# A change to a kernel

A Trainium2 kernel in raw Bass. Each change is traced through the code before it is run; then its result is given, and at the end why.

## The inputs

From the reference program:

~~~python
kernel_name = 'mk_decoder_preln_d2_seqx_r4_d52c7d'
~~~

The reference program's inputs, by name, type and shape:

~~~text
x: float32 [2, 1024, 256]
ctx_1024: float32 [2, 64, 256]
L0_attn_Wq: float32 [256, 1024]
L0_attn_Wkv: float32 [256, 2048]
L0_attn_Wo: float32 [1024, 256]
L0_attn_bo: float32 [256]
L0_attn_rel_emb: float32 [32, 16]
L0_xattn_Wq: float32 [256, 512]
L0_xattn_Wk: float32 [256, 512]
L0_xattn_Wv: float32 [256, 512]
L0_xattn_Wo: float32 [512, 256]
L0_xattn_bo: float32 [256]
L0_ffn_norm_weight: float32 [256]
L0_ffn_gate_weight: bfloat16 [8, 256]
L0_ffn_gate_bias: bfloat16 [8]
L0_ffn_mlp1_weight: bfloat16 [8, 512, 256]
L0_ffn_mlp1_bias: bfloat16 [8, 512]
L0_ffn_mlp2_weight: bfloat16 [8, 256, 256]
L0_ffn_mlp2_bias: bfloat16 [8, 256]
L1_attn_la_wqs: float32 [16, 256, 64]
L1_attn_la_wks: float32 [16, 256, 64]
L1_attn_la_wvs: float32 [16, 256, 64]
L1_attn_la_pw: float32 [1024, 256]
L1_attn_la_pb: float32 [256]
L1_attn_la_g: float32 [256]
L1_attn_la_b: float32 [256]
L1_attn_lf_w1: float32 [256, 1024]
L1_attn_lf_b1: float32 [1024]
L1_attn_lf_w2: float32 [1024, 256]
L1_attn_lf_b2: float32 [256]
L1_attn_lf_g: float32 [256]
L1_attn_lf_b: float32 [256]
L1_attn_sa_wqs: float32 [16, 256, 64]
L1_attn_sa_wks: float32 [16, 256, 64]
L1_attn_sa_wvs: float32 [16, 256, 64]
L1_attn_sa_pw: float32 [1024, 256]
L1_attn_sa_pb: float32 [256]
L1_attn_sa_g: float32 [256]
L1_attn_sa_b: float32 [256]
L1_attn_pf_w1: float32 [256, 1024]
L1_attn_pf_b1: float32 [1024]
L1_attn_pf_w2: float32 [1024, 256]
L1_attn_pf_b2: float32 [256]
L1_attn_pf_g: float32 [256]
L1_attn_pf_b: float32 [256]
L1_xattn_W_qa: float32 [8, 256, 256]
L1_xattn_b_qa: float32 [8, 256]
L1_xattn_W_ka: float32 [8, 256, 256]
L1_xattn_b_ka: float32 [8, 256]
L1_xattn_W_va: float32 [8, 256, 256]
L1_xattn_b_va: float32 [8, 256]
L1_xattn_W_qt: float32 [8, 256, 256]
L1_xattn_b_qt: float32 [8, 256]
L1_xattn_W_kt: float32 [8, 256, 256]
L1_xattn_b_kt: float32 [8, 256]
L1_xattn_W_vt: float32 [8, 256, 256]
L1_xattn_b_vt: float32 [8, 256]
L1_xattn_W_o: float32 [8, 256, 256]
L1_xattn_b_o: float32 [8, 256]
L1_xattn_W_ffn: float32 [8, 256, 256]
L1_xattn_b_ffn: float32 [8, 256]
L1_xattn_gamma: float32 [8, 256]
L1_xattn_beta: float32 [8, 256]
L1_xattn_gating_factor: float32 [8]
L1_ffn_Wg: float32 [256, 8]
L1_ffn_A: float32 [8, 256, 16]
L1_ffn_B: float32 [8, 16, 256]
~~~

## The kernel

This version passes the check below. Parts that the changes do not touch are left out, as marked.

~~~python
import math
from contextlib import ExitStack
import numpy as np
import concourse.bass as bass
from concourse import mybir
F32 = mybir.dt.float32
F32R = mybir.dt.float32r
BF16 = mybir.dt.bfloat16
ALU = mybir.AluOpType
ACT = mybir.ActivationFunctionType
AX = mybir.AxisListType
P = 128
D = 256
KC = D // P
B, T = 2, 1024
N = B * T
CH = 512
# ... lines 18 to 20 left out
CP = PT * P
NP = N // CP
BP = T // CP
EPS = 1e-5
H0, DH = 16, 64
HP = H0 // 2
NKEY = 64
XH, WIN = 8, 4
WK = NKEY // WIN
E0, I0 = 8, 256
LIMIT, ALPHA = 7.0, 1.702
SEG = 32
FF = 1024
EH, EHD = 8, 32
# ... lines 35 to 38 left out
FILL = 16
ROUTED = E0 * N + (E0 - 1) * CP
FILLS = -(-ROUTED // P // FILL)
class Signals:
    def __init__(self, nc, phase):
        self.nc, self.phase, self.made, self.ctx = nc, phase, {}, ExitStack()
    def __call__(self, name):
        if name not in self.made:
            self.made[name] = self.ctx.enter_context(self.nc.semaphore(f"{self.phase}_{name}"))
# ... lines 48 to 56 left out
class Banks:
    def __init__(self, sig, banks, units):
        self.sig, self.banks, self.units = sig, banks, units
        self.at = {u: i for i, u in enumerate(units)}
    def __call__(self, stage, n):
        return self.banks[self.at[stage, n] % len(self.banks)]
    def take(self, pe, stage, n):
        i = self.at[stage, n]
        if i >= len(self.banks):
            holder, m = self.units[i - len(self.banks)]
            pe.wait_ge(self.sig(f"{holder}_out"), m + 1)
        return self(stage, n)
class Turns:
    def __init__(self, psum):
        self.psum, self.count, self.unit, self.holder, self.taken = psum, 0, {}, {}, {}
    def add(self, sig, units, banks):
        for stage, n in units:
            bank = min(banks, key=lambda b: self.taken.get(b, -1))
            self.unit[sig.phase, stage, n] = bank, self.holder.get(bank)
            self.holder[bank] = sig, stage, n
            self.taken[bank] = self.count
            self.count += 1
    def of(self, sig):
        return TurnsOf(self, sig)
class TurnsOf:
    def __init__(self, turns, sig):
        self.turns, self.sig = turns, sig
    def __call__(self, stage, n):
        return self.turns.psum[:, self.turns.unit[self.sig.phase, stage, n][0], :]
    def take(self, pe, stage, n):
        held = self.turns.unit[self.sig.phase, stage, n][1]
        if held:
            sig, holder, m = held
            pe.wait_ge(sig(f"{holder}_out"), m + 1)
        return self(stage, n)
# ... lines 92 to 102 left out
def norm_buffers(sb, name, tiles=PT):
# ... lines 104 to 106 left out
    tiles = st.shape[1]
# ... lines 108 to 117 left out
    tiles = rs.shape[1]
# ... lines 119 to 134 left out
def part_columns(pe, sig, banks, stage, n, rows, ident, dt=F32):
    bank = banks.take(pe, stage, n)
    if dt != F32:
        bank = bank.bitcast(dt)
    for k in range(KC):
        for t in range(PT):
            last = pe.transpose(bank[:, (k * PT + t) * P:(k * PT + t + 1) * P], rows[:, t, k * P:(k + 1) * P], ident[:, :])
    last.then_inc(sig(f"{stage}_ps"), 1)
def part_projected(pe, sig, banks, stage, s, weight, cols, count):
    for u in range(count // 2):
        bank = banks.take(pe, stage, s * (count // 2) + u)
# ... lines 146 to 151 left out
def part_rows(pe, sig, banks, stage, n, cols, weight, pieces, width=D):
    bank = banks.take(pe, stage, n)
# ... lines 154 to 160 left out
def split_projected(pe, sig, banks, stage, s, weight, cols, count, parts=None):
    terms = passes(KC)
    for u in parts or range(count // 2):
        bank = banks.take(pe, stage, s * (count // 2) + u)
# ... lines 165 to 170 left out
def split_rows(pe, sig, banks, stage, n, cols, weight, pieces):
    terms = passes(pieces)
    bank = banks.take(pe, stage, n)
# ... lines 174 to 178 left out
def prepare(nc, A, S, K, psum, hT, raw, W):
    ident, identb, mhalf = K["ident"], K["identb"], K["mhalf"]
    with ExitStack() as ctx:
        sig = Signals(nc, "s")
# ... lines 183 to 187 left out
        ctxT, pe_, hc = sb("ctxT", [P, KC, P]), sb("pe", [P, KC, NKEY]), sb("hc", [P, KC, P])
# ... lines 189 to 197 left out
        ek = sb("ek", [P, B, 2, KC, 4 * NKEY])
        ev = sb("ev", [P, B, D])
# ... lines 200 to 205 left out
        with nc.Block() as block:
            @block.sync
            def _(sp):
# ... lines 209 to 213 left out
                sp.dma_start(S["ek"].rearrange("b p n -> p b n"),
                             ek[:, :, :, :, :].rearrange("p b s m k -> p b (s m k)")).then_inc(sig("st"), 16)
                sp.wait_ge(sig("ev_out"), 1)
                sp.dma_start(S["ev"].rearrange("b p n -> p b n"), ev[:, :, :]).then_inc(sig("st"), 16)
# ... lines 218 to 224 left out
            def _(g):
# ... lines 226 to 233 left out
                for b in range(B):
                    g.tensor_tensor(hc[:, :, b * NKEY:(b + 1) * NKEY], ctxT[:, :, b * NKEY:(b + 1) * NKEY],
# ... lines 236 to 238 left out
                g.memset(ek[:, :, :, :, :], 0.0).then_inc(sig("zeroed"), 1)
                rstd(3)
            @block.scalar
            def _(a):
# ... lines 243 to 262 left out
                for hd in range(2):
                    for hp in range(4):
                        keys = psum[hd * DH:(hd + 1) * DH, 4, hp * P:(hp + 1) * P].rearrange("p (w k) -> p w k", k=WK)
                        last = a.activation(kb[hd * DH:(hd + 1) * DH, :, hp, hd * WK:(hd + 1) * WK], keys, ACT.Copy)
# ... lines 267 to 281 left out
            def _(pe):
# ... lines 283 to 307 left out
                for s in range(2):
                    for b in range(B):
                        for k in range(KC):
                            last = pe.matmul(psum[s * NKEY:(s + 1) * NKEY, 0, b * D:(b + 1) * D],
                                             ctxT[:, k, b * NKEY:(b + 1) * NKEY], wev[:, s, k, :],
# ... lines 313 to 349 left out
            def _(v):
# ... lines 351 to 361 left out
                for hd in range(2):
                    for hp in range(4):
                        vals = psum[hd * DH:(hd + 1) * DH, 5, hp * P:(hp + 1) * P].rearrange("p (w k) -> p w k", k=WK)
                        last = v.tensor_copy(vb[hd * DH:(hd + 1) * DH, :, hp, hd * WK:(hd + 1) * WK], vals)
# ... lines 366 to 368 left out
                chain(v.tensor_scalar(gate[:, :], gate[:, :], EHD ** -0.5, None, ALU.mult))
                for s in range(2):
                    v.wait_ge(sig("ek_ps"), s + 1)
                    for m in range(KC):
# ... lines 373 to 377 left out
                        chain(v.tensor_scalar(t1[:, i, :], t1[:, i, :], gate[:, 0:1] if s else EHD ** -0.5, None, ALU.mult))
                    for hd in range(4):
                        rows = slice(hd * EHD, (hd + 1) * EHD)
                        for b in range(B):
                            last = v.tensor_copy(ek[rows, b, s, :, hd * NKEY:(hd + 1) * NKEY],
                                                 t1[rows, 2 * s:2 * s + 2, b * NKEY:(b + 1) * NKEY])
                        last.then_inc(sig("ek_out"), 1)
                v.wait_ge(sig("ev_ps"), 1)
                v.tensor_tensor(ev[:, :, :], psum[:, 0, :].rearrange("p (b n) -> p b n", b=B),
# ... lines 387 to 392 left out
                for u, (c, k) in enumerate(units):
                    v.wait_ge(sig("hT_hi"), u + 1)
                    cols = slice(c * CH, (c + 1) * CH)
                    v.tensor_tensor(hT[1][:, k, cols], psum[:, empty[u][0], :], hT[0][:, k, cols].bitcast(F32), ALU.subtract)
        return [sig]
def self_attention(nc, A, S, K, psum, early):
    ident = K["ident"]
    with ExitStack() as ctx:
# ... lines 401 to 408 left out
        KT = T // P
        GQ = 2 * P
        strip = sb("strip", [P, 2, 2, STRIP])
        QH, QL, KH, KL = (sb(n, [P, B, T], F32R, lies) for n, lies in (("QH", 32), ("QL", 32), ("KH", 96), ("KL", 96)))
        V = sb("V", [P, B, KT, P])
# ... lines 414 to 416 left out
        pT = sb("pT", [P, 2, 2, KT, GQ])
        o = sb("o", [P, 2, GQ])
        blocks = [(pair, b) for pair in range(HP) for b in range(B)]
        tiles = [(pair, b, qt) for pair, b in blocks for qt in range(KT)]
        NI, NG = len(tiles), len(tiles) // 2
        parts = [("k", 0), ("k", 1), ("q", 0), ("q", 1)] + [("v", c) for c in range(KT // 2)]
        NU = len(parts)
# ... lines 424 to 430 left out
        def probs(st, j):
            n, hl = st // 2, st % 2
            qt = tiles[n][2]
            return pT[:, n // 2 % 2, hl, 4 * j:4 * j + 4, (qt % 2) * P:(qt % 2 + 1) * P]
        sig = Signals(nc, "a")
# ... lines 436 to 438 left out
        with nc.Block() as block:
            @block.sync
            def _(sp):
# ... lines 442 to 452 left out
                for g in range(NG):
# ... lines 454 to 462 left out
                    if NG // 2 <= g < NG // 2 + FILLS:
                        i = g - NG // 2
                        sp.wait_ge(early["have"]("fill"), 1)
                        rows = slice(i * FILL, min((i + 1) * FILL, ROUTED // P))
                        part = S["xs"].rearrange("(p n) d -> p n d", p=P)[:, rows, :].rearrange("p n d -> p (n d)")
# ... lines 468 to 470 left out
                    if g == NG - 7:
                        sp.wait_ge(sig(f"st{(g - 1) % 2}"), 16 * ((g - 1) // 2 + 1))
                        load_rows(sp, early["have"], 0, early["rows"])
# ... lines 474 to 480 left out
            def _(pe):
                def scores(n):
# ... lines 483 to 487 left out
                    q = slice(qt * P, (qt + 1) * P)
                    for c in range(2):
                        k = slice(c * CH, (c + 1) * CH)
                        for i, (qq, kk) in enumerate(((QH, KH), (QL, KH), (QH, KL))):
                            for hl in range(2):
                                rows = slice(hl * DH, (hl + 1) * DH)
                                last = pe.matmul(scores_banks(hl)[:, c, :], qq[rows, b, q], kk[rows, b, k],
# ... lines 495 to 507 left out
                def values(g, half):
# ... lines 509 to 515 left out
                    for kt in range(half * KT // 2, (half + 1) * KT // 2):
                        for hl in range(2):
                            rows = slice(hl * DH, (hl + 1) * DH)
                            last = pe.matmul(bank_o[rows, 0:GQ], V[:, b, kt, rows], pT[:, g % 2, hl, kt, :],
# ... lines 520 to 522 left out
                def project(u):
# ... lines 524 to 530 left out
                    tok = slice(b * T + c * CH, b * T + (c + 1) * CH)
                    if what in "qk":
                        col = slice(0, P) if what == "q" else slice(P, 2 * P)
                        for i, (ws, hs, k) in enumerate(terms):
                            last = pe.matmul(bank, W[:, ws, k, col], hT[hs][:, k, tok], start=i == 0, stop=i == len(terms) - 1)
                    else:
                        for t in range(2):
                            tile = slice(b * T + (2 * c + t) * P, b * T + (2 * c + t + 1) * P)
# ... lines 539 to 635 left out
            def _(v):
# ... lines 637 to 656 left out
                def project(u):
# ... lines 658 to 660 left out
                    if what == "k":
                        tok = slice(c * CH, (c + 1) * CH)
                        last = v.tensor_tensor(KL[:, b, tok], bank, KH[:, b, tok].bitcast(F32), ALU.subtract)
                    elif what == "q":
                        tok = slice((1 - c) * CH, (2 - c) * CH)
                        last = v.scalar_tensor_tensor(QL[:, b, tok], bank[:, ::-1], -DH ** -0.5, QH[:, b, tok].bitcast(F32),
                                                      ALU.mult, ALU.subtract)
                    else:
                        rows = V[:, b, 2 * c:2 * c + 2, :]
                        last = v.tensor_tensor(rows, rows, bank.rearrange("p (t s n) -> p t s n", t=2, s=2)[:, :, 1, :], ALU.add)
# ... lines 671 to 702 left out
def load_rows(sp, have, s, rows):
    for dst, src in rows:
        sp.dma_start(dst, src).then_inc(have(f"rows{s}"), 16)
# ... lines 706 to 708 left out
def mixture_rows(A, S, slots, s):
    oT, x, wkeys, wvals = slots[s % 2]
    tok = slice(s * CP, (s + 1) * CP)
    return [(oT[:, :, :], S["oT"][:, :, tok].rearrange("h p n -> p h n")),
            (x[:, :, :], A["x"][tok, :].rearrange("(t p) d -> p t d", p=P)),
# ... lines 714 to 726 left out
def mixture_early(nc, ctx, A, S):
# ... lines 728 to 738 left out
    early["rows"] = mixture_rows(A, S, [early["slot"]], 0)
# ... lines 740 to 748 left out
class OneBank:
    def __init__(self, bank):
        self.bank = bank
    def __call__(self, stage, n):
        return self.bank
    def take(self, pe, stage, n):
        return self.bank
CROSSED = (2 * KC * FF + 3 * HP * CP + 2 * H0 * SEG + 2 * PT * D) * 4 + 2 * LINE
def mixture_places(at, made):
# ... lines 758 to 768 left out
    pT = made("pT", [P, CP], F32, at)
    at = max(at + CP * 4, crossed + CROSSED)
    return {"x1": x1, "h": h, "hT": hT, "pr": pr, "pT": pT, "end": at}
def part_scores(pe, sig, banks, s, cols, wkeys):
    bank = banks.take(pe, "bs", s)
# ... lines 774 to 778 left out
def first_mixture_tile(nc, A, K, bank, early, sb, past, projected):
    ident, mhalf = K["ident"], K["mhalf"]
    sig, have = early["sig"], early["have"]
    banks = OneBank(bank)
    at = early["end"]
    where = early["places"] = mixture_places(at, lambda name, shape, dt, at: nc.alloc_sbuf_tensor_at(f"b_{name}", shape, dt, offset=at))
    x1, h, hT, pr, pT = (where[n] for n in ("x1", "h", "hT", "pr", "pT"))
# ... lines 786 to 807 left out
    def scalar(a, k):
# ... lines 809 to 814 left out
        elif k == 5:
            a.wait_ge(sig("bp_ps"), 1)
            a.activation(pT[:, :], bank[:, 0:CP], ACT.Copy).then_inc(sig("bp_out"), 1)
# ... lines 818 to 854 left out
def cross_and_mixture(nc, ctx, A, S, K, psum, early, old):
    ident, identb, mhalf, rev = K["ident"], K["identb"], K["mhalf"], K["rev"]
    sig, have = early["sig"], early["have"]
# ... lines 858 to 874 left out
    h, hT, pr, pT = (places[n] for n in ("h", "hT", "pr", "pT"))
# ... lines 876 to 910 left out
    best, at = sb("best", [P, PT, E0]), sb("at", [P, PT, E0], mybir.dt.uint32)
    place, gap, ratio = sb("place", [P, NP, 2, PT]), sb("gap", [P, PT]), sb("ratio", [P, PT])
# ... lines 913 to 922 left out
    NU = (N * 2 - E0) // CP + E0
    upto, full, limit = sb("upto", [P, E0, E0]), sb("full", [P, E0, E0]), sb("limit", [P, E0])
    turn_i, turn = sb("turn_i", [P, NU], mybir.dt.int32), sb("turn", [P, NU])
    tiles, ends, skipped = sb("tiles", [P, E0]), sb("ends", [P, E0]), sb("skipped", [P, E0])
# ... lines 927 to 931 left out
    def order(r):
        a, b, c = r, r - 1, r - 2
        every = [("ay", a + 1), ("mT", c), ("mg", c), ("bT", a), ("bp", b), ("by", b), ("bs", a), ("mr", c), ("ay_rest", a + 1)]
        if r == 0:
            every = [("ay", 1), ("ay_rest", 1)]
        if r == NP + 1:
            every += [("mc", 0), ("br", 0)]
        return [(stage, s) for stage, s in every if 0 <= s < NP and not (s == 0 and stage in ("bT", "bp", "bs"))]
    every_round = range(NP + 2)
    turns = Turns(psum)
    following = Signals(nc, "g")
    for r in every_round:
        for stage, s in order(r):
            if stage != "ay_rest":
                turns.add(sig, [(stage, s)], range(8))
    ahead = 2
    every_unit = range(-ahead - 1, NU)
    for i in every_unit:
        if i + ahead + 1 < NU:
            turns.add(sig, [("xt", i + ahead + 1)], range(8))
        if 0 <= i + ahead < NU:
            turns.add(sig, [("ug", i + ahead)], range(8))
            turns.add(sig, [("ul", i + ahead)], range(8))
        if i >= 0:
            turns.add(sig, [("m2", i)], range(8))
    turns.add(following, [("dT", 0)] + [("dq", u) for u in range(4)] + [("dk", u) for u in range(4)], range(8))
    banks = turns.of(sig)
    def loaded(eng, s):
        if s < 2:
            eng.wait_ge(have(f"rows{s}"), 16 * 4)
        else:
            eng.wait_ge(sig(f"lx{s % 3}"), 16 * 2 * ((s - 2) // 3 + 1))
    def loaded_context(eng, s):
        if s < 2:
            eng.wait_ge(have(f"rows{s}"), 16 * 4)
# ... lines 967 to 970 left out
    def sync(sp, then):
        def fetch(s):
            tok = slice(s * CP, (s + 1) * CP)
# ... lines 974 to 976 left out
            sp.dma_start(oT[:, :, :], S["oT"][:, :, tok].rearrange("h p n -> p h n")).then_inc(sig(f"lx{s % 3}"), 16)
            sp.dma_start(x[:, :, :], A["x"][tok, :].rearrange("(t p) d -> p t d", p=P)).then_inc(sig(f"lx{s % 3}"), 16)
# ... lines 979 to 983 left out
        def store(s):
            r = s % 2
            rows = then["rows"][:, s, :, :] if s < 2 else x3[:, r, :, :]
            sp.wait_ge(sig("x3"), s + 1)
            sp.dma_start(S["x3"][s * CP:(s + 1) * CP, :].rearrange("(t p) d -> p t d", p=P),
                         rows).then_inc(sig(f"st{r}"), 16)
            grid = S["x3p"].rearrange("(b i s t l) d -> b s l i t d", b=B, i=SEG, s=BP, t=PT)
            for l in range(P // SEG):
                sp.dma_start(grid[s // BP, s % BP, l, :, :, :],
                             rows[l * SEG:(l + 1) * SEG, :, :]).then_inc(sig(f"st{r}"), 16)
# ... lines 994 to 1029 left out
    def tensor(pe, then):
# ... lines 1031 to 1036 left out
        def attention(stage, s):
            if stage == "ay":
                loaded(pe, s)
                pe.wait_ge(have("wo"), 16)
                banks.take(pe, "ay", s)
# ... lines 1042 to 1051 left out
            elif stage == "bp":
                pe.wait_ge(sig("b_probs"), s + 1)
                bank = banks.take(pe, "bp", s)
# ... lines 1055 to 1058 left out
            elif stage == "by":
                loaded_context(pe, s)
                pe.wait_ge(sig("bp_out"), s + 1)
                bank = banks.take(pe, "by", s)
                for t in range(PT):
                    last = pe.matmul(bank[:, t * D:(t + 1) * D], pT[:, t * P:(t + 1) * P], wvals[s % 3][:, :], start=True, stop=True)
                last.then_inc(sig("by_ps"), 1)
        def routing(stage, s):
            if stage == "br":
                pe.wait_ge(sig("made"), 9)
                pe.transpose(banks.take(pe, "br", 0)[0:NB, 0:P], b1l[:, :], ident[:, :]).then_inc(sig("br_ps"), 1)
# ... lines 1070 to 1072 left out
            elif stage == "mg":
                pe.wait_ge(sig("mT_out"), s + 1)
                pe.wait_ge(have("gate"), 16 * 3)
                bank = banks.take(pe, "mg", s)
# ... lines 1077 to 1081 left out
            elif stage == "mr":
# ... lines 1083 to 1086 left out
                bank = banks.take(pe, "mr", s)
# ... lines 1088 to 1095 left out
            elif stage == "mc":
                pe.wait_ge(sig("m_seen"), NP)
                pe.matmul(banks.take(pe, "mc", 0)[:, 0:E0], ones[:, :], seen[:, NP, :], start=True, stop=True).then_inc(sig("mc_ps"), 1)
# ... lines 1099 to 1108 left out
        def up(j):
            e = expert[j]
            pe.wait_ge(sig("xt_out"), j + 1)
            for half, stage in enumerate(("ug", "ul")):
                bank = banks.take(pe, stage, j)
# ... lines 1114 to 1123 left out
        def down(j):
            e = expert[j]
            pe.wait_ge(sig("m_lo"), j + 1)
            bank = banks.take(pe, "m2", j)
# ... lines 1128 to 1152 left out
    def scalar(a, then):
# ... lines 1154 to 1175 left out
        for r in every_round:
# ... lines 1177 to 1196 left out
            if 0 < b < NP:
                a.wait_ge(sig("bp_ps"), b + 1)
                a.wait_ge(sig("by_ps"), b)
                a.activation(pT[:, :], banks("bp", b)[:, 0:CP], ACT.Copy).then_inc(sig("bp_out"), 1)
# ... lines 1201 to 1296 left out
    def vector(v, then):
# ... lines 1298 to 1352 left out
        def two_best(s):
# ... lines 1354 to 1363 left out
            chain(v.tensor_copy(place[:, s, :, :], at[:, :, 0:2].rearrange("p t k -> p k t")))
            if s:
                v.wait_ge(sig("m_spot"), s)
            chain(v.tensor_tensor(chosen[:, :, :], over_tiles(eight[:, :], 2 * PT),
                                  spread(place[:, s, :, :].rearrange("p k t -> p (k t)"), E0), ALU.is_equal))
# ... lines 1369 to 1411 left out
        def refound():
            chain(v.tensor_tensor(moved[:, :], ends[:, :], tiles[:, :], ALU.subtract))
            chain(v.scalar_tensor_tensor(moved[:, :], moved[:, :], float(CP), region[:, :], ALU.mult, ALU.subtract))
            chain(v.tensor_tensor(match[:, :, :], over_tiles(eight[:, :], NP * 2 * PT),
                                  spread(place[:, :, :, :].rearrange("p s k t -> p (s k t)"), E0), ALU.is_equal))
# ... lines 1417 to 1420 left out
        def combined(s):
# ... lines 1422 to 1436 left out
            rows = then["rows"][:, s, :, :] if s < 2 else x3[:, r, :, :]
            v.tensor_tensor(rows, x2[:, s, :, :], mo[:, :, :], ALU.add).then_inc(sig("x3"), 1)
# ... lines 1439 to 1515 left out
    return {"signals": [sig, have], "routed": routed, "rows_stored": rows_stored, "where": where, "following": following, "turns": turns, "sync": sync, "tensor": tensor,
            "scalar": scalar, "gpsimd": gpsimd, "vector": vector}
def group_attentions(nc, A, S, K, psum, before):
# ... lines 1519 to 1524 left out
    sig, have = before["following"], Signals(nc, "gw")
# ... lines 1526 to 1536 left out
        both = over(holder, name, [P, 2, pieces, width], F32R, lies)
# ... lines 1538 to 1541 left out
    qT, kT = over("crossed", "qT", [P, HP, CP]), over("crossed", "kT", [P, HP, CP])
# ... lines 1543 to 1589 left out
    turns = before["turns"]
    turns.add(sig, units, range(8))
    banks = turns.of(sig)
# ... lines 1593 to 1598 left out
        at = s % NP * CP
# ... lines 1600 to 1609 left out
    def load_projections(sp, step):
        if 0 <= step < 2 * PIECES:
            i, part = (WK_, WV)[step // PIECES], step % PIECES
            cols = slice(part % 2 * 512, (part % 2 + 1) * 512)
# ... lines 1614 to 1624 left out
    def sync(sp, then):
        def fetch(s):
            if local(s):
                sp.wait_ge(sig("dl_h"), PT * (s - 1))
            else:
                sp.wait_ge(sig("e_pb"), s - 1)
                sp.wait_ge(sig("dT_ps"), s - 1)
                sp.wait_ge(sig("st"), stores(((s - NP) // BP + 1) * BP))
            dst, rows = rows_in(s)
            sp.dma_start(dst, rows).then_inc(sig(f"ld_{'x' if local(s) else 'e'}{s % 2}"), 16)
# ... lines 1635 to 1645 left out
        def store(s):
            at = s % NP * CP
            sp.wait_ge(sig("result"), s + 1)
            if local(s):
                grid = S["a2p"].rearrange("(b i s t l) d -> b s l i t d", b=B, i=SEG, s=BP, t=PT)
                for l in range(P // SEG):
                    sp.dma_start(grid[s // BP, s % BP, l, :, :, :],
# ... lines 1653 to 1697 left out
    def tensor(pe, then):
        def scores(s, t):
            for par in range(2):
                bank = banks.take(pe, "ds", 4 * s + 2 * t + par)
                half_rows = slice(par * DH, (par + 1) * DH)
                for m in range(HP):
                    for q in range(P // SEG):
                        tok = slice(t * P + q * SEG, t * P + (q + 1) * SEG)
                        last = pe.matmul(bank[q * SEG:(q + 1) * SEG, m * SEG:(m + 1) * SEG],
                                         qT[half_rows, m, tok], kT[half_rows, m, tok], start=True, stop=True)
                last.then_inc(sig("ds_ps"), 1)
        def values(s, t):
            pe.wait_ge(sig("d_turned"), PT * s + t + 1)
            pe.wait_ge(sig("dv_out"), 4 * s + 2 * (t + 1))
            if t == 0:
                for g in range(P // SEG):
                    banks.take(pe, "do", 4 * s + g)
            for m in range(HP):
                for par in range(2):
                    for g in range(P // SEG):
                        part = slice(g * SEG, (g + 1) * SEG)
                        last = pe.matmul(banks("do", 4 * s + g)[par * DH:(par + 1) * DH, (t * HP + m) * SEG:(t * HP + m + 1) * SEG],
                                         val[part, t, (2 * m + par) * DH:(2 * m + par + 1) * DH],
                                         prT[part, t, par * HP + m, :], start=True, stop=True)
                        if t == PT - 1 and m == HP - 1 and par == 1:
                            last.then_inc(sig("do_ps"), 1)
        def own_values(s, t):
            pe.wait_ge(sig("w_lo"), ready(s, WV))
            for n in range(2):
                bank = banks.take(pe, "dv", 4 * s + 2 * t + n)
# ... lines 1728 to 1780 left out
    def scaled_queries(a, s, units):
        for u in units:
# ... lines 1783 to 1785 left out
            a.activation(qT[:, 2 * u:2 * u + 2, :], halves(banks("dq", 4 * s + u)), ACT.Copy,
# ... lines 1787 to 1924 left out
    def keys(v, s, us):
# ... lines 1926 to 1938 left out
    def vector(v, then, combined):
        chain = Chain(v, sig("v_chain"))
        def shifted(s, t):
            if s:
                v.wait_ge(sig("d_turned"), PT * (s - 1) + t + 1)
            for par in range(2):
                n = 4 * s + 2 * t + par
                v.wait_ge(sig("ds_ps"), n + 1)
                sc = banks("ds", n)[:, 0:HP * SEG].rearrange("p (m k) -> p m k", k=SEG)
                heads = slice(par * HP, (par + 1) * HP)
# ... lines 1949 to 1981 left out
        for s in range(NG + 1):
# ... lines 1983 to 2001 left out
            if front and back:
                keys(v, s, (0, 1))
# ... lines 2004 to 2007 left out
            if front and back:
                keys(v, s, (2, 3))
# ... lines 2010 to 2028 left out
                low_columns(v, "dT", s + 1, eT)
            if front:
                inverse(s, 1)
                transposed(s, 0)
            if back:
                low_hidden(s - 1, (0,))
            if not back:
                combined(NP - 3)
            if front:
                transposed(s, 1)
            if not back:
                combined(NP - 2)
            if back:
                low_hidden(s - 1, (1,))
            if back:
                low_hidden(s - 1, (2, 3))
            if s == 1:
                low_part(v, 0, W2)
            if s == NP - 1:
                low_part(v, 1, WK_)
            if s == NP:
                low_part(v, 1, PW)
            if s == NG - 1:
                then["low_parts"](v)
            if front:
                outputs(s, range(4))
            if back and front:
                last_sum(s - 1)
            if not back:
                combined(NP - 1)
            if back and front:
                last_norm(s - 1)
            if s == NG - 1:
                then["first_norm"](v)
        then["steps_vector"](v, last_sum, last_norm)
    return {"rows": x, "load_queries": load_queries, "load_projections": load_projections, "load_output": load_output, "load_rest": load_rest, "first_units": first_units,
            "high_part": lambda a, i: high_part(a, 0, i), "first_columns": lambda a: high_columns(a, 0),
            "first_queries": lambda a, units: scaled_queries(a, 0, units), "root": root,
            "residual": residual, "first_stats": first_sums, "first_norm": first_norm,
            "low_part": lambda v, i: low_part(v, 0, i), "low_columns": lambda v: low_columns(v, "dT", 0, eT),
            "first_keys": lambda v, units: keys(v, 0, units), "free": room["attended"],
            "signals": [sig, have], "sig": sig, "where": where, "turns": turns, "tiles": NG, "sync": sync, "tensor": tensor,
            "scalar": scalar, "gpsimd": gpsimd, "vector": vector}
def context_and_low_rank(nc, A, S, K, psum, out, before, stored):
    ident, mhalf, rev = K["ident"], K["mhalf"], K["rev"]
    sig, have = Signals(nc, "e"), Signals(nc, "ew")
    past, where, NG = before["sig"], dict(before["where"], free=before["free"]), before["tiles"]
    def over(holder, name, shape, dt=F32):
        made = nc.alloc_sbuf_tensor_at(f"e_{name}", shape, dt, offset=where[holder])
        where[holder] += (math.prod(shape[1:]) * 4 + 31) // 32 * 32
        return made
    def sb(name, shape, dt=F32):
        return over("free", name, shape, dt)
    wq, cs = over("wq", "wq", [P, 4, KC, D]), over("wq", "cs", [P, 2, T])
    x = over("wk", "x", [P, NP, PT, D])
    wq2 = over("wv", "wq2", [P, 4, 2, KC, D], F32R)
    hT = over("eT", "hT", [P, 2, KC, CP], F32R)
    qT = over("qT", "qT", [P, 2, 2, KC, CP])
    ek, ev = over("kT", "ek", [P, B, 2, KC, 4 * NKEY]), over("pw", "ev", [P, B, D])
    pr = over("val", "pr", [P, PT, EH, P])
    turned = over("pr", "turned", [P, 2, KC, CP])
    HR = 3
    h = over("e", "h", [P, HR, PT, D])
    pT = over("pw", "pT", [P, EH, CP])
    vec, bias = over("pw", "vec", [P, 4, D]), over("pw", "bias", [P, 2, D], F32R)
    wf = over("w1", "wf", [P, KC, D])
    fw, fb = over("w1", "fw", [P, KC, E0 * R + E0]), over("w1", "fb", [P, 1, D])
    y, f = (over("w1", n, [P, PT, D]) for n in ("y", "f"))
    gT, fT = (over("w1", n, [P, KC, CP]) for n in ("gT", "fT"))
    oT = over("w1", "oT", [P, KC, CP])
    x5, o = over("w2", "x5", [P, 2, PT, D]), over("w2", "o", [P, 2, PT, D])
    wo = over("w2", "wo", [P, KC, D])
    hw, hwT = over("w2", "hw", [P, PT, E0 * R]), over("w2", "hwT", [P, 1, CP])
    bq, gb = sb("bq", [P, 4, KC]), sb("gb", [P, 2, KC])
    even, mean = sb("even", [P, P]), sb("mean", [P, P], F32R)
    HALF = P // 2
    NU = PT * KC
    nmx, total = sb("nmx", [P, NU, 4]), sb("total", [P, NU, 4])
    en, yn, fn = (norm_buffers(sb, n) for n in ("en", "yn", "fn"))
    best, at = sb("best", [P, PT, E0]), sb("at", [P, PT, E0], mybir.dt.uint32)
    place, gap, ratio, share = sb("place", [P, PT, 2]), sb("gap", [P, PT]), sb("ratio", [P, PT]), sb("share", [P, 2, PT])
    one, second, comb = (sb(n, [P, PT, E0]) for n in ("one", "second", "comb"))
    def order(s):
        every = [("es", s, n) for n in range(NU)] + [
            ("gT", s - 1, 0), ("eT", s + 1, 0), ("ep", s, 0), ("ew", s - 1, 0), ("ep", s, 1), ("eq", s + 1, 0),
            ("ep", s, 2), ("eq", s + 1, 1), ("ep", s, 3), ("eq", s + 1, 2), ("fh", s - 2, 0), ("eo", s, 0), ("eo", s, 1),
            ("eq", s + 1, 3), ("fo", s - 2, 0), ("fT", s - 1, 0), ("ey", s, 0), ("fl", s - 1, 0)]
        if s >= NP - 1:
            every = [("es", s, n) for n in range(NU)] + [
                ("ep", s, 0), ("gT", s - 1, 0), ("ep", s, 1), ("ew", s - 1, 0), ("ep", s, 2), ("ep", s, 3),
                ("eo", s, 0), ("eo", s, 1), ("ey", s, 0), ("fh", s - 2, 0), ("fo", s - 2, 0),
                ("fT", s - 1, 0), ("fl", s - 1, 0)]
        return [(stage, p, n) for stage, p, n in every if 0 <= p < NP]
    every_step = range(NP + 2)
    per = {"eq": 4, "es": NU, "ep": NU, "eo": KC}
    turns = before["turns"]
    last = NG - 1
    turns.add(past, [("dy", last)], range(8))
    turns.add(sig, [("eT", 0)] + [("eq", i) for i in range(4)] + [("gb", 0)], range(8))
    turns.add(past, [("fT", last)] + [("f1", 4 * last + i) for i in range(4)], range(8))
    turns.add(sig, [("es", i) for i in range(NU)], range(7))
    turns.add(past, [("fy", last)], range(7))
    for s in every_step:
        for stage, p, n in order(s):
            if (stage, p) != ("es", 0):
                turns.add(sig, [(stage, p * per.get(stage, 1) + n)], (7,) if stage == "fl" else range(7))
    banks = turns.of(sig)
    rows = [[(x[:, s, :, :], S["x4p"][s * CP:(s + 1) * CP, :].rearrange("(t p) d -> p t d", p=P))] for s in range(NP)]
    def load(sp, count):
        sp.wait_ge(past("dq_ps"), 4 * NG)
        sp.dma_start(wq[:, :, :, :], A["e_wq"]).then_inc(have("wq"), 16)
        sp.dma_start(bq[:, :, :], A["e_bq"]).then_inc(have("cs"), 16)
        sp.dma_start(cs[:, :, :], A["e_cs"]).then_inc(have("cs"), 16)
        sp.wait_ge(past("dk_ps"), 4 * NG)
        sp.wait_ge(past("st"), count)
        for s in range(NP - 2):
            load_rows(sp, have, s, rows[s])
        sp.wait_ge(past("ds_ps"), 4 * NG)
        sp.dma_start(ek[:, :, :, :, :].rearrange("p b s m k -> p b (s m k)"), S["ek"].rearrange("b p n -> p b n")).then_inc(have("k"), 16)
    def load_last_but_one(sp, count):
        sp.wait_ge(past("st"), count)
        load_rows(sp, have, NP - 2, rows[NP - 2])
        sp.wait_ge(past("dy_ps"), NG)
        sp.dma_start(vec[:, :, :], A["e_vec"]).then_inc(have("vec"), 16)
        sp.dma_start(ev[:, :, :], S["ev"].rearrange("b p n -> p b n")).then_inc(have("v"), 16)
        sp.wait_ge(past("f1_ps"), 4 * NG)
        sp.dma_start(wf[:, :, :], A["e_wf"]).then_inc(have("wf"), 16)
        sp.dma_start(fw[:, :, :], A["f_w"]).then_inc(have("f"), 16)
        sp.dma_start(fb[:, 0, :], A["f_b"]).then_inc(have("f"), 16)
        sp.wait_ge(past("fy_ps"), NG)
        sp.dma_start(wo[:, :, :], A["e_wo"]).then_inc(have("wo"), 16)
    def load_last(sp, count):
        sp.wait_ge(past("st"), count)
        load_rows(sp, have, NP - 1, rows[NP - 1])
    def sync(sp):
        grid = out.rearrange("b (j s t l) d -> b s l j t d", j=SEG, s=BP, t=PT)
        for s in range(NP):
            sp.wait_ge(sig("fo_out"), s + 1)
            for l in range(P // SEG):
                sp.dma_start(grid[s // BP, s % BP, l, :, :, :],
                             o[l * SEG:(l + 1) * SEG, s % 2, :, :]).then_inc(stored(f"st{s % 2}"), 16)
        for r in range(2):
            sp.wait_ge(stored(f"st{r}"), 16 * (P // SEG) * NP // 2)
    def attention(pe, stage, s, i):
        n = s * per.get(stage, 1) + i
        if stage == "eT":
            pe.wait_ge(sig("en_h"), PT * (s + 1))
            part_columns(pe, sig, banks, "eT", s, h[:, s % HR, :, :], ident)
        elif stage == "eq":
            pe.wait_ge(sig("eT_out"), s + 1)
            pe.wait_ge(sig("w_lo"), i + 1)
            bank = banks.take(pe, "eq", n)
            terms = passes(KC)
            for m in range(KC):
                for j, (wp, cp, k) in enumerate(terms):
                    last = pe.matmul(bank[:, m * CP:(m + 1) * CP], wq2[:, i, wp, k, m * P:(m + 1) * P], hT[:, cp, k, :],
                                     start=j == 0, stop=j == len(terms) - 1)
            last.then_inc(sig("eq_ps"), 1)
        elif stage == "es":
# ... lines 2188 to 2197 stand in the diff
            pe.wait_ge(sig("e_probs"), n + 1)
            bank = banks.take(pe, "ep", n)
            for j in range(4):
                last = pe.transpose(bank[:, j * P:(j + 1) * P], pr[:, t, 4 * m + j, :], ident[:, :])
            last.then_inc(sig("ep_ps"), 1)
        elif stage == "eo":
            pe.wait_ge(sig("ep_out"), NU * (s + 1))
            pe.wait_ge(have("v"), 16)
            bank = banks.take(pe, "eo", n)
            for j in range(4):
                hd = 4 * i + j
                last = pe.matmul(bank[j * EHD:(j + 1) * EHD, 0:CP], ev[:, s // BP, hd * EHD:(hd + 1) * EHD], pT[:, hd, :],
                                 start=True, stop=True)
            last.then_inc(sig("eo_ps"), 1)
    def biased_rows(pe, stage, s, cols, weight, row):
        bank = banks.take(pe, stage, s)
        for t in range(PT):
            pe.matmul(bank[:, t * D:(t + 1) * D], mean[:, :], bias[:, row, :], start=True, stop=False)
            for k in range(KC):
                last = pe.matmul(bank[:, t * D:(t + 1) * D], cols[:, k, t * P:(t + 1) * P], weight[:, k, :],
                                 start=False, stop=k == KC - 1)
        last.then_inc(sig(f"{stage}_ps"), 1)
    def vector_columns(pe):
        pe.wait_ge(have("vec"), 16)
        bank = banks.take(pe, "gb", 0)
        for i in range(2):
            for k in range(KC):
                last = pe.transpose(bank[:, (i * KC + k) * P:(i * KC + k + 1) * P], vec[:, 1 + i, k * P:(k + 1) * P], ident[:, :])
        last.then_inc(sig("gb_ps"), 1)
    def behind(pe, stage, s):
        if stage == "ey":
            pe.wait_ge(sig("eo_out"), KC * (s + 1))
            pe.wait_ge(have("wo"), 16)
            pe.wait_ge(sig("b_lo"), 1)
            biased_rows(pe, "ey", s, oT, wo, 0)
        elif stage == "gT":
            pe.wait_ge(sig("yn_h"), PT * (s + 1))
            part_columns(pe, sig, banks, "gT", s, y, ident)
        elif stage == "ew":
            pe.wait_ge(sig("gT_out"), s + 1)
            pe.wait_ge(have("wf"), 16)
            biased_rows(pe, "ew", s, gT, wf, 1)
        elif stage == "fT":
            pe.wait_ge(sig("fn_h"), PT * (s + 1))
            part_columns(pe, sig, banks, "fT", s, f, ident)
        elif stage == "fl":
            pe.wait_ge(sig("fT_out"), s + 1)
            pe.wait_ge(have("f"), 32)
            part_rows(pe, sig, banks, "fl", s, fT, fw, KC, width=E0 * R + E0)
        elif stage == "fh":
            pe.wait_ge(sig("fl_out"), s + 1)
            bank = banks.take(pe, "fh", s)
            for t in range(PT):
                last = pe.transpose(bank[:, t * P:(t + 1) * P], hw[:, t, :], ident[:, :])
            last.then_inc(sig("fh_ps"), 1)
        elif stage == "fo":
            pe.wait_ge(sig("fh_out"), s + 1)
            part_rows(pe, sig, banks, "fo", s, hwT, fb, 1)
    def first_queries(pe):
        attention(pe, "eT", 0, 0)
        for i in range(4):
            attention(pe, "eq", 0, i)
        vector_columns(pe)
    def first_scores(pe):
        for i in range(NU):
            attention(pe, "es", 0, i)
    def tensor(pe):
        for s in every_step:
            for stage, p, n in order(s):
                if (stage, p) == ("es", 0):
                    continue
                if stage in ("eT", "eq", "es", "ep", "eo"):
                    attention(pe, stage, p, n)
                else:
                    behind(pe, stage, p)
    def high_parts(a):
        a.wait_ge(have("wq"), 16)
        a.wait_ge(past("dv_ps"), 4 * NG)
        for i in range(4):
            a.activation(wq2[:, i, 0, :, :], wq[:, i, :, :], ACT.Copy).then_inc(sig("w_hi"), 1)
    def high_columns(a, s):
        a.wait_ge(sig("eT_ps"), s + 1)
        if s:
            a.wait_ge(sig("eq_ps"), 4 * s)
        a.activation(hT[:, 0, :, :], halves(banks("eT", s)), ACT.Copy).then_inc(sig("eT_hi"), 1)
    def first_columns(a):
        high_columns(a, 0)
        a.wait_ge(sig("even"), 1)
        a.activation(mean[:, :], even[:, :], ACT.Copy).then_inc(sig("b_hi"), 1)
        a.wait_ge(have("vec"), 16)
        for i, row in enumerate((0, 3)):
            a.activation(bias[:, i, :], vec[:, row, :], ACT.Copy).then_inc(sig("b_hi"), 1)
        a.wait_ge(sig("gb_ps"), 1)
        a.activation(gb[:, :, :], banks("gb", 0).rearrange("p (i k q) -> p i k q", i=2, k=KC)[:, :, :, 0],
                     ACT.Copy).then_inc(sig("gb_out"), 1)
    def scalar(a):
        def columns(stage, s, cols, reader, count):
            a.wait_ge(sig(f"{stage}_ps"), s + 1)
            if s:
                a.wait_ge(sig(reader), count * s)
            a.activation(cols[:, :, :], halves(banks(stage, s)), ACT.Copy).then_inc(sig(f"{stage}_out"), 1)
        def ranks(s):
            a.wait_ge(sig("fh_ps"), s + 1)
            if s:
                a.wait_ge(sig("fo_ps"), s)
            a.activation(hwT[:, 0, :], banks("fh", s)[:, 0:CP], ACT.Copy).then_inc(sig("fh_out"), 1)
        def exps(s, i):
            t, m = i // KC, i % KC
            a.wait_ge(sig("e_max"), NU * s + i + 1)
            if s:
                a.wait_ge(sig("ep_ps"), NU * (s - 1) + i + 1)
            bank = banks("es", NU * s + i)
            for j in range(4):
                last = a.activation(pr[:, t, 4 * m + j, :], bank[:, j * P:(j + 1) * P], ACT.Exp,
                                    bias=nmx[:, i, j:j + 1], accum_out=total[:, i, j:j + 1])
            last.then_inc(sig("es_out"), 1)
        def probs(s, i):
            t, m = i // KC, i % KC
            a.wait_ge(sig("ep_ps"), NU * s + i + 1)
            if s:
                a.wait_ge(sig("eo_ps"), KC * s)
            a.activation(pT[:, 4 * m:4 * m + 4, t * P:(t + 1) * P],
                         banks("ep", NU * s + i).rearrange("p (h q) -> p h q", h=4), ACT.Copy).then_inc(sig("ep_out"), 1)
        def scaled_columns(s):
            a.wait_ge(sig("gT_ps"), s + 1)
            if s:
                a.wait_ge(sig("ew_ps"), s)
            else:
                a.wait_ge(sig("gb_out"), 1)
            for k in range(KC):
                last = a.activation(gT[:, k, :], halves(banks("gT", s))[:, k, :], ACT.Identity,
                                    scale=gb[:, 0, k:k + 1], bias=gb[:, 1, k:k + 1])
            last.then_inc(sig("gT_out"), 1)
        def two_exponentials(s):
            a.wait_ge(sig("f_gap"), s + 1)
            a.activation(ratio[:, :], gap[:, :], ACT.Exp).then_inc(sig("f_exp"), 1)
        for s in every_step:
            front, back, tail = 0 <= s < NP, 0 < s <= NP, s > 1
            last = s == NP - 1
            if front:
                exps(s, 0)
                exps(s, 1)
            if back and not last:
                scaled_columns(s - 1)
            if 0 < s + 1 < NP:
                high_columns(a, s + 1)
            if front:
                exps(s, 2)
# ... lines 2346 to 2368 left out
    def queries(g, s, kind):
        g.wait_ge(sig("eq_out"), 4 * s + 2 * (kind + 1))
        g.tensor_tensor(qT[:, s % 2, kind, :, :], qT[:, s % 2, kind, :, :], turned[:, kind, :, :], ALU.add).then_inc(sig("e_q"), 1)
# ... lines 2372 to 2396 left out
    def first_stats(v, s):
        v.wait_ge(have(f"rows{s}"), 16)
# ... lines 2399 to 2407 left out
    def rotated(v, s, i):
        kind, sw = i // 2, i % 2
# ... lines 2410 to 2412 left out
        if s > 1:
            v.wait_ge(sig("es_ps"), NU * (s - 1))
        dst = turned[:, kind, :, :] if sw else qT[:, s % 2, kind, :, :]
        for m in range(KC):
            last = v.scalar_tensor_tensor(dst[:, m, :], banks("eq", 4 * s + i)[:, m * CP:(m + 1) * CP],
                                          bq[:, i, m:m + 1], cs[:, sw, s % BP * CP:(s % BP + 1) * CP], ALU.add, ALU.mult)
# ... lines 2419 to 2427 left out
    def low_parts(v):
        v.memset(even[:, :], 1.0 / HALF).then_inc(sig("even"), 1)
# ... lines 2430 to 2436 left out
    def first_rotated(v, kind):
        v.wait_ge(have("cs"), 32)
        rotated(v, 0, 2 * kind)
        rotated(v, 0, 2 * kind + 1)
    def vector(v, last_sum, last_norm):
        chain = Chain(v, sig("v_chain"))
        def highest(s, i):
            v.wait_ge(sig("es_ps"), NU * s + i + 1)
            if s:
                v.wait_ge(sig("es_out"), NU * (s - 1) + i + 1)
            sc = banks("es", NU * s + i).rearrange("p (h k) -> p h k", h=4)
# ... lines 2448 to 2473 left out
        def two_best(s):
            v.wait_ge(sig("fl_ps"), s + 1)
            ranks = tiles_of(banks("fl", s))
# ... lines 2477 to 2481 left out
            chain(v.tensor_scalar(place[:, :, :], at[:, :, 0:2], -1.0, float(E0), ALU.mult, ALU.add))
            for i, part in enumerate((one, second)):
                chain(v.tensor_tensor(part[:, :, :], over_tiles(rev[:, :], PT), spread(place[:, :, i], E0), ALU.is_equal))
        def weighted(s):
            ranks = tiles_of(banks("fl", s))
# ... lines 2487 to 2503 left out
        for i, row in enumerate((0, 3)):
            last = v.tensor_tensor(bias[HALF:P, i, :], vec[HALF:P, row, :], bias[HALF:P, i, :].bitcast(F32), ALU.subtract)
# ... lines 2506 to 2579 left out
        last = context_and_low_rank(nc, A, S, K, psum, out, groups, stored)
# ... lines 2581 to 2605 left out
def program(nc, A, out):
    def scratch(name, shape, dt=F32):
        return nc.dram_tensor(name, shape, dt, kind="Internal").ap()
    S = {"table": scratch("table", [H0, 2 * T]),
         "wkeys": scratch("wkeys", [B * WIN, P, KC * P]), "wvals": scratch("wvals", [B * WIN, P, D]),
         "ek": scratch("ek", [B, P, 2 * KC * 4 * NKEY]), "ev": scratch("ev", [B, P, D]),
# ... lines 2612 to 2614 left out
    with ExitStack() as ctx:
# ... lines 2616 to 2618 left out
        psum = ctx.enter_context(nc.psum_tensor("psum", [P, 8, 512], F32))
# ... lines 2620 to 2638 left out
def _tables():
# ... lines 2640 to 2642 left out
    pos = np.arange(NKEY, dtype=f32)[:, None]
    ang = pos / np.power(f32(10000.0), f32(2.0) * np.arange(D // 2, dtype=f32) / f32(D))
    sinus = np.zeros((NKEY, D), f32)
    sinus[:, 0::2], sinus[:, 1::2] = np.sin(ang), np.cos(ang)
    freq = f32(1.0) / np.power(f32(10000.0), np.arange(0, EHD, 2, dtype=f32) / f32(EHD))
    def rotary(at):
        ang = at.astype(f32)[:, None] * freq[None, :]
        ang = np.concatenate([ang, ang], -1)
        sign = np.where(np.arange(EHD) % 2 == 0, f32(-1.0), f32(1.0))
        both = np.stack([np.cos(ang), np.sin(ang) * sign])
        return np.tile(both.transpose(2, 0, 1), (P // EHD, 1, 1)).astype(f32)
    n = np.arange(T)
    strided = n % SEG * SEG + n // SEG
    return {"hot": hot, "posT": _pieces(sinus.T), "e_kcs": rotary(np.tile(np.arange(NKEY), B)), "e_cs": rotary(strided),
# ... lines 2657 to 2662 left out
def _layout(i):
    e = 3
    x = i["x"]
    ctxT = _pieces(i["ctx_1024"].reshape(B * NKEY, D).T)
# ... lines 2667 to 2679 left out
    A = {
# ... lines 2681 to 2692 left out
        "e_bv": np.concatenate([np.broadcast_to(xw[n], (NKEY, D)) for n in ("b_va", "b_vt")]),
# ... lines 2694 to 2708 left out
def kernel(**inputs):
# ... lines 2710 to 2713 left out
    for name, a in {**_layout({k: np.asarray(v) for k, v in inputs.items()}), **_tables()}.items():
        a = np.ascontiguousarray(a)
        arrays[f"in_{name}"] = a
        A[name] = nc.dram_tensor(f"in_{name}", a.shape, mybir.dt.from_np(a.dtype), kind="ExternalInput").ap()
    out = nc.dram_tensor("out", (B, T, D), F32, kind="ExternalOutput").ap()
    program(nc, A, out)
    return run_bass_kernel_spmd(nc, [arrays], core_ids=[0]).results[0]["out"]
~~~

## The check

Each version is built for the chip and then run in the instruction-level simulator with its race detector on. The run must end, and the outputs must be finite and agree with the reference within bounds. A version can fail by a data race, a semaphore race, a deadlock, NaN or inf, wrong values, a read of memory that it has not written, or a refusal by the build. The simulator fills memory that was never written with NaN and refuses most reads of bytes that still belong to an earlier tile.

## Change 1, to the kernel above

~~~diff
--- before.py
+++ after.py
@@ -2188,10 +2188,15 @@
             t, m = i // KC, i % KC
             pe.wait_ge(sig("e_q"), 2 * (s + 1))
             pe.wait_ge(have("k"), 16)
-            bank = banks.take(pe, "es", n).rearrange("p (h k) -> p h k", h=4)
+            bank = banks.take(pe, "es", n)
             for kind in range(2):
-                last = pe.matmul(bank[:, :, kind * NKEY:(kind + 1) * NKEY], qT[:, s % 2, kind, m, t * P:(t + 1) * P],
-                                 ek[:, s // BP, kind, m, :].rearrange("p (h k) -> p h k", h=4), start=True, stop=True)
+                for q in range(P // EHD):
+                    tok = slice(t * P + q * EHD, t * P + (q + 1) * EHD)
+                    for hd in range(4):
+                        rows = slice(hd * EHD, (hd + 1) * EHD)
+                        last = pe.matmul(bank[q * EHD:(q + 1) * EHD, (2 * hd + kind) * NKEY:(2 * hd + kind + 1) * NKEY],
+                                         qT[rows, s % 2, kind, m, tok], ek[rows, s // BP, kind, m, hd * NKEY:(hd + 1) * NKEY],
+                                         start=True, stop=True)
             last.then_inc(sig("es_ps"), 1)
         elif stage == "ep":
             t, m = i // KC, i % KC
~~~

### Trace

1. The diff has one hunk, in `attention`, stage "es".
 - `bank = banks.take(pe, "es", n)` loses its rearrange. Same bank, same take wait.
 - The full 128-row matmul per `kind` becomes loops over `q` in 0..3 and `hd` in 0..3. It touches `qT[rows, s % 2, kind, m, tok]`, `ek[rows, s // BP, kind, m, ...]` and `bank[q*32.., (2*hd+kind)*64..]`.
 - `last.then_inc(sig("es_ps"), 1)` is unchanged.

2. Shapes. P // EHD = 128 // 32 = 4, so there are 2*4*4 = 32 matmuls per unit. The first has kind 0, q 0, hd 0: stationary `qT` [32 rows, 32 tokens], moving `ek` [32 rows, 64 keys], out `bank[0:32, 0:64]`. A middle one has kind 0, q 2, hd 1: rows 32:64, tokens t*128+64 to t*128+96, out `bank[64:96, 128:192]`. The last has kind 1, q 3, hd 3: rows 96:128, out `bank[96:128, 448:512]`. All 128 partitions by 512 columns are written exactly once, so no cell is left unwritten.

3. Is the column layout the same? The old view gave head h columns h*128, with kind*64 inside it. The new start is (2*hd+kind)*64 = hd*128 + kind*64. `highest` and `exps` still read head j at j*128, so the columns agree.

4. Do the values agree? `prepare` clears `ek` with `g.memset(ek..., 0.0)` and copies `t1[rows, ...]` into `ek[rows, b, s, :, hd*NKEY:...]`. Column block hd is therefore nonzero only on rows hd*32..hd*32+31. The 128-row product added zeros outside those rows, and the new product omits them. The sums match. Stationary and moving start at the same partition, one of 0, 32, 64, 96. The output starts at 32q. These are legal tile positions and the operands remain F32.

5. Do the start flags harm neighbours? Each matmul has `start=True, stop=True`. The Trainium skill's PSUM page says that a first matmul clears only has_written bits over the bank and the written quadrants, not data. No later matmul accumulates here, so every overwritten result stays.

6. Cross-engine order. The `e_q`, `have("k")` and take waits precede all 32 matmuls, and `es_ps` rises on the last. The Trainium skill's TensorE page says that MATMULs complete in program order, so one increment covers readers. The waits `es_ps >= NU * (s - 1)` in `rotated` still cover the reads of `qT`. These close.

7. Is each pair of TensorE writes safe against each other? The row tile comes from `rows` (32*hd) and the column tile from the output partitions (32*q). Within one q, trips hd = 0, 1, 2, 3 are consecutive and target row tiles 0, 32, 64, 96. All four write the same bank and the same quadrant q: columns 0:64, 128:192, 256:384's first half, and 384:448, with no wait between them.

8. A correction to the third range: hd 2 with kind 0 writes 256:320. The four ranges are disjoint, but disjointness is not the test. The Trainium skill's PSUM page says that different row tiles cannot access one PSUM bank at the same time, that software must order them, and that two TensorE writes from different row tiles of one tiling mode into one bank and quadrant raise a collision. Matmuls in different row groups run concurrently, starting some nanoseconds apart, so in-order completion does not separate the writes.

9. Does anything in the block order them? Between hd 0 and hd 1 there is no semaphore, drain or other instruction. (q 0, hd 3) is followed by (q 1, hd 0), again another row tile in the same bank, but in another quadrant. The old matmul used all 128 rows, one row tile, so it had no such pair.

10. Comparison with neighbouring tilings. In `group_attentions`, `scores` takes a separate bank per `par`, thus per row half, and its four `q` share a row tile. `values` takes bank `4 * s + g` for each row group g. `self_attention` uses `scores_banks(hl)` per row half. In each, different row tiles have different banks. The new "es" is the one printed place where four row tiles share a bank.

11. Weighing. Layout, values, bits, waits and operand legality hold. The fault is the unordered pair of row tiles in one PSUM bank, present from the first unit (hd 0 and hd 1 at s = 0) on every schedule. The forecast is a PSUM bank conflict reported as a race; the remaining doubt is whether the simulator models conflicts within TensorE, since otherwise the numbers come out right.

Verdict before the run: it fails with a data race (chance of passing: 17 in 100).

### Result

The version failed with a data race.

~~~text
PsumBankConflict: PSUM bank conflict (core 0): PE WRITE(psum) and the earlier PE WRITE(psum) both use PSUM bank 0, partitions 0-31, and nothing orders them: the earlier instruction is PE instruction #14965 and engine PE is only synchronized with PE instructions through #14916. PSUM collision: two Tensor Engine matmuls from different row tiles (stationary operands at SBUF partitions 0 and 32, tiling mode 32x32) write the same PSUM bank quadrant (partitions 0-31 and 0-31) without ordering. The PE array runs different row tiles of one tiling mode concurrently; on trn2 this is NRT error 1004 (PSUM_COLLISION) at 4 or more fp32 columns per matmul and silently wrong sums at 1-2 columns.
Prior Instruction I-25303 :  PE Matmult wait:S[e_eq_out]>=4 out=[dt.float32@psum_set:[[4096, 32], [1, 64]]] in=[dt.float32@e_ek_12069_set:[[2048, 32], [1, 64]], dt.float32@e_qT_12068_set:[[2048, 32], [1, 32]]] start_tensor_calc=True stop_tensor_calc=True tile_size=(32, 32) tile_position=(0, 0) 
Current Instruction I-25304 :  PE Matmult out=[dt.float32@psum_set+128:[[4096, 32], [1, 64]]] in=[dt.float32@e_ek_12069_set+65600:[[2048, 32], [1, 64]], dt.float32@e_qT_12068_set+65536:[[2048, 32], [1, 32]]] start_tensor_calc=True stop_tensor_calc=True tile_size=(32, 32) tile_position=(32, 0) 
~~~

## Trying a fix

Steps 7 to 9 found this: PE #14965 is I-25304, row tile 32, colliding with I-25303, row tile 0, on bank 0, partitions 0-31. The `hd` loop sets it off. A completion wait between row tiles can repair it.

~~~diff
--- before.py
+++ after.py
@@ -2190,9 +2190,12 @@
             pe.wait_ge(have("k"), 16)
             bank = banks.take(pe, "es", n)
-            for kind in range(2):
-                for q in range(P // EHD):
-                    tok = slice(t * P + q * EHD, t * P + (q + 1) * EHD)
-                    for hd in range(4):
-                        rows = slice(hd * EHD, (hd + 1) * EHD)
+            for hd in range(4):
+                rows = slice(hd * EHD, (hd + 1) * EHD)
+                if hd:
+                    last.then_inc(sig("es_row"), 1)
+                    pe.wait_ge(sig("es_row"), 3 * n + hd)
+                for kind in range(2):
+                    for q in range(P // EHD):
+                        tok = slice(t * P + q * EHD, t * P + (q + 1) * EHD)
                         last = pe.matmul(bank[q * EHD:(q + 1) * EHD, (2 * hd + kind) * NKEY:(2 * hd + kind + 1) * NKEY],
                                          qT[rows, s % 2, kind, m, tok], ek[rows, s // BP, kind, m, hd * NKEY:(hd + 1) * NKEY],
~~~

With `hd` outermost, each row tile finishes its eight matmuls before the next starts, because `es_row` rises on the eighth and is awaited. Units run in order of `n`, with three increments each, so `3 * n + hd` is exact. The next unit's bank is guarded by `take`. The four `q` of one trip share a row tile and use separate quadrants. The remaining risk is one more semaphore, which looks small. Chance of passing: 88 in 100.

The patched version passed the check.

The run confirms that waiting on `es_row` between row tiles satisfies the check; the patched version was not run on a chip. The patch cures the fault and keeps the 32-row products, but gives up the overlap of row tiles within a unit. The try wrote "PE #14965 is I-25304"; the message gives #14965 to "the earlier instruction", which is I-25303.

## Why change 1 failed

The deciding rule is in the message: different row tiles of one tiling mode may not write one bank and quadrant without ordering. Before the change, each matmul used all 128 rows, so a unit had one row tile and queue order was enough.

A chip would be harmed too: each write has 64 fp32 columns, and the message gives error 1004 on trn2 from 4 columns up.

The trace in hindsight. Steps 7 and 8 decided it. Step 9's further pair, (q 0, hd 3) then (q 1, hd 0), lies in different quadrants; the message reports a pair within one quadrant, so the run does not decide that further pair, and the case does not need it. Step 10 rested partly on `scores_banks`, whose definition is left out. The failing run settles step 11's doubt: the checker does model two TensorE writes from different row tiles. The trace named no second fault, and the patched version showed none under the check.

To carry over. When a matmul is split along the contraction rows, list for each bank and 32-partition quadrant which row tiles write it. If two row tiles of one tiling mode write one without ordering, disjoint columns do not save it.
